# Causal mask of the layer-0 row maxima moved from TensorE mask matmuls into fused add-and-reduce instructions on VectorE

A Trainium2 kernel in raw Bass, reviewed for correctness before it was run.

## The reference

~~~python
import numpy as np
import jax
import jax.numpy as jnp
def _softmax(x, axis=-1):
    return jax.nn.softmax(x, axis=axis)
def _gelu(x):
    return jax.nn.gelu(x, approximate=True)
def _silu(x):
    return jax.nn.silu(x)
def _sigmoid(x):
    return jax.nn.sigmoid(x)
def _layernorm(x, axis=-1, eps=1e-05):
    m = jnp.mean(x, axis=axis, keepdims=True)
    v = jnp.var(x, axis=axis, keepdims=True)
    return (x - m) / jnp.sqrt(v + eps)
def _scatter_add(tgt, idx, src, axis=0):
    return tgt.at[idx].add(src)
def _segment_sum(src, seg, n):
    return jax.ops.segment_sum(src, seg, n)
kernel_name = 'mk_seq_preln_d2_jaxref_r8_5a2305'
def setup_inputs(seed: int=0):
    np.random.seed(seed)
    _w = jnp.asarray
    def _L0_attn_setup():
        import jax, jax.numpy as jnp
        import numpy as np
        NUM_HEADS = 16
        LAMBDA = 0.1
        HADAMARD_SCALE = 0.05
        ROPE_BASE = 10000.0
        def _rope(t):
            hd = t.shape[-1]
            S = t.shape[2]
            half = hd // 2
            inv_freq = 1.0 / ROPE_BASE ** (jnp.arange(half, dtype=jnp.float32) / half)
            ang = jnp.arange(S, dtype=jnp.float32)[:, None] * inv_freq[None, :]
            cos = jnp.cos(ang).astype(t.dtype)
            sin = jnp.sin(ang).astype(t.dtype)
            t1, t2 = (t[..., :half], t[..., half:])
            return jnp.concatenate([t1 * cos - t2 * sin, t2 * cos + t1 * sin], axis=-1)
        def _rotate_half(t):
            half = t.shape[-1] // 2
            return jnp.concatenate([-t[..., half:], t[..., :half]], axis=-1)
        key = jax.random.key(seed)
        ks = jax.random.split(key, 6)
        B, S, D = (2, 256, 128)
        scale = 1.0 / np.sqrt(D).astype(np.float32)
        x = jax.random.normal(ks[0], (B, S, D), jnp.float32)
        Wq = jax.random.normal(ks[1], (D, D), jnp.float32) * scale
        Wk = jax.random.normal(ks[2], (D, D), jnp.float32) * scale
        Wv = jax.random.normal(ks[3], (D, D), jnp.float32) * scale
        Wo = jax.random.normal(ks[4], (D, D), jnp.float32) * scale
        gate_w = jax.random.normal(ks[5], (D // NUM_HEADS,), jnp.float32) * 0.01
        return {'x': x, 'Wq': Wq, 'Wk': Wk, 'Wv': Wv, 'Wo': Wo, 'gate_w': gate_w}
    _L0_attn_in = _L0_attn_setup()
    def _L0_ffn_setup():
        import jax, jax.numpy as jnp
        import numpy as np
        HIDDEN = 128
        INTER = 512
        key = jax.random.key(seed)
        k1, k2, k3, k4, k5 = jax.random.split(key, 5)
        hidden_states = jax.random.normal(k1, (4, 256, HIDDEN), dtype=jnp.float32)
        W1 = jax.random.normal(k2, (HIDDEN, INTER), dtype=jnp.float32) * (1.0 / np.sqrt(HIDDEN))
        b1 = jax.random.normal(k3, (INTER,), dtype=jnp.float32) * 0.02
        W2 = jax.random.normal(k4, (INTER, HIDDEN), dtype=jnp.float32) * (1.0 / np.sqrt(INTER))
        b2 = jax.random.normal(k5, (HIDDEN,), dtype=jnp.float32) * 0.02
        return {'hidden_states': hidden_states, 'W1': W1, 'b1': b1, 'W2': W2, 'b2': b2}
    _L0_ffn_in = _L0_ffn_setup()
    def _L1_attn_setup():
        import jax, jax.numpy as jnp
        import numpy as np
        import math
        H = 16
        EPS = 1e-05
        key = jax.random.key(seed)
        ks = jax.random.split(key, 4)
        B, T, D = (2, 256, 128)
        s = 1.0 / math.sqrt(D)
        return {'x': jax.random.normal(ks[0], (B, T, D), dtype=jnp.float32), 'ln_g': jnp.ones((D,), jnp.float32), 'ln_b': jnp.zeros((D,), jnp.float32), 'Wq': jax.random.normal(ks[1], (D, D), jnp.float32) * s, 'bq': jnp.zeros((D,), jnp.float32), 'Wk': jax.random.normal(ks[2], (D, D), jnp.float32) * s, 'bk': jnp.zeros((D,), jnp.float32), 'Wv': jax.random.normal(ks[3], (D, D), jnp.float32) * s, 'bv': jnp.zeros((D,), jnp.float32)}
    _L1_attn_in = _L1_attn_setup()
    def _L1_ffn_setup():
        import jax, jax.numpy as jnp
        import numpy as np
        DIM = 128
        HIDDEN = 384
        SCALE = 1.0 / 127.0
        def _dequant(w_int, dtype):
            return w_int.astype(dtype) * jnp.asarray(SCALE, dtype)
        key = jax.random.key(seed)
        k_x, k_g, k_u, k_d = jax.random.split(key, 4)
        x = jax.random.normal(k_x, (4, 256, DIM), dtype=jnp.float32)
        w_gate = jax.random.randint(k_g, (HIDDEN, DIM), -127, 128, dtype=jnp.int32)
        w_up = jax.random.randint(k_u, (HIDDEN, DIM), -127, 128, dtype=jnp.int32)
        w_down = jax.random.randint(k_d, (DIM, HIDDEN), -127, 128, dtype=jnp.int32)
        return {'x': x, 'w_gate': w_gate, 'w_up': w_up, 'w_down': w_down}
    _L1_ffn_in = _L1_ffn_setup()
    _d = {'L0_attn_x': _L0_attn_in['x'], 'L0_attn_Wq': _L0_attn_in['Wq'], 'L0_attn_Wk': _L0_attn_in['Wk'], 'L0_attn_Wv': _L0_attn_in['Wv'], 'L0_attn_Wo': _L0_attn_in['Wo'], 'L0_attn_gate_w': _L0_attn_in['gate_w'], 'L0_ffn_W1': _L0_ffn_in['W1'], 'L0_ffn_b1': _L0_ffn_in['b1'], 'L0_ffn_W2': _L0_ffn_in['W2'], 'L0_ffn_b2': _L0_ffn_in['b2'], 'L1_attn_ln_g': _L1_attn_in['ln_g'], 'L1_attn_ln_b': _L1_attn_in['ln_b'], 'L1_attn_Wq': _L1_attn_in['Wq'], 'L1_attn_bq': _L1_attn_in['bq'], 'L1_attn_Wk': _L1_attn_in['Wk'], 'L1_attn_bk': _L1_attn_in['bk'], 'L1_attn_Wv': _L1_attn_in['Wv'], 'L1_attn_bv': _L1_attn_in['bv'], 'L1_ffn_w_gate': _L1_ffn_in['w_gate'], 'L1_ffn_w_up': _L1_ffn_in['w_up'], 'L1_ffn_w_down': _L1_ffn_in['w_down']}
    _x0 = _d['L0_attn_x']
    _d['L0_attn_x'] = jax.random.normal(jax.random.fold_in(jax.random.key(seed), 1), (8, 256, 128), dtype=_x0.dtype)
    del _x0
    return _d
def reference(L0_attn_x, L0_attn_Wq, L0_attn_Wk, L0_attn_Wv, L0_attn_Wo, L0_attn_gate_w, L0_ffn_W1, L0_ffn_b1, L0_ffn_W2, L0_ffn_b2, L1_attn_ln_g, L1_attn_ln_b, L1_attn_Wq, L1_attn_bq, L1_attn_Wk, L1_attn_bk, L1_attn_Wv, L1_attn_bv, L1_ffn_w_gate, L1_ffn_w_up, L1_ffn_w_down):
    def _L0_attn_ref(x, Wq, Wk, Wv, Wo, gate_w):
        import jax, jax.numpy as jnp
        import numpy as np
        NUM_HEADS = 16
        LAMBDA = 0.1
        HADAMARD_SCALE = 0.05
        ROPE_BASE = 10000.0
        def _rope(t):
            hd = t.shape[-1]
            S = t.shape[2]
            half = hd // 2
            inv_freq = 1.0 / ROPE_BASE ** (jnp.arange(half, dtype=jnp.float32) / half)
            ang = jnp.arange(S, dtype=jnp.float32)[:, None] * inv_freq[None, :]
            cos = jnp.cos(ang).astype(t.dtype)
            sin = jnp.sin(ang).astype(t.dtype)
            t1, t2 = (t[..., :half], t[..., half:])
            return jnp.concatenate([t1 * cos - t2 * sin, t2 * cos + t1 * sin], axis=-1)
        def _rotate_half(t):
            half = t.shape[-1] // 2
            return jnp.concatenate([-t[..., half:], t[..., :half]], axis=-1)
        B, S, D = x.shape
        H = NUM_HEADS
        hd = D // H
        def heads(W):
            return (x @ W.T).reshape(B, S, H, hd).transpose(0, 2, 1, 3)
        Q = _rope(heads(Wq))
        K = _rope(heads(Wk))
        V = heads(Wv)
        causal = jnp.tril(jnp.ones((S, S), dtype=bool))
        inv_sqrt_d = 1.0 / jnp.sqrt(jnp.asarray(hd, x.dtype))
        def attend(q, k):
            s = (jnp.einsum('bhsd,bhtd->bhst', q, k) + LAMBDA * jnp.einsum('bhsd,bhtd->bhst', q * q, k * k)) * inv_sqrt_d
            s = jnp.where(causal, s, jnp.asarray(-1000000000.0, s.dtype))
            a = jax.nn.softmax(s, axis=-1)
            return jnp.einsum('bhst,bhtd->bhsd', a, V)
        out1 = attend(Q, K)
        out2 = attend(_rotate_half(Q), _rotate_half(K))
        out = 0.5 * (out1 + out2) + HADAMARD_SCALE * (out1 * out2) * gate_w
        out = out.transpose(0, 2, 1, 3).reshape(B, S, D)
        return out @ Wo.T
    def _L0_ffn_ref(hidden_states, W1, b1, W2, b2):
        import jax, jax.numpy as jnp
        import numpy as np
        HIDDEN = 128
        INTER = 512
        h = jax.nn.relu(jnp.einsum('bsh,hi->bsi', hidden_states, W1) + b1)
        return jnp.einsum('bsi,ih->bsh', h, W2) + b2
    def _L1_attn_ref(x, ln_g, ln_b, Wq, bq, Wk, bk, Wv, bv):
        import jax, jax.numpy as jnp
        import numpy as np
        import math
        H = 16
        EPS = 1e-05
        B, T, D = x.shape
        mu = jnp.mean(x, axis=-1, keepdims=True)
        var = jnp.mean(jnp.square(x - mu), axis=-1, keepdims=True)
        xn = (x - mu) * jax.lax.rsqrt(var + EPS) * ln_g + ln_b
        q = (xn @ Wq + bq).reshape(B, T, H, D // H)
        k = (xn @ Wk + bk).reshape(B, T, H, D // H)
        v = (xn @ Wv + bv).reshape(B, T, H, D // H)
        scale = 1.0 / math.sqrt(D // H)
        attn = jnp.einsum('bnhd,bmhd->bnmh', q, k) * scale
        w = jax.nn.softmax(attn, axis=2)
        y = jnp.einsum('bnmh,bmhd->bnhd', w, v).reshape(B, T, D)
        return y
    def _L1_ffn_ref(x, w_gate, w_up, w_down):
        import jax, jax.numpy as jnp
        import numpy as np
        DIM = 128
        HIDDEN = 384
        SCALE = 1.0 / 127.0
        def _dequant(w_int, dtype):
            return w_int.astype(dtype) * jnp.asarray(SCALE, dtype)
        wg = _dequant(w_gate, x.dtype)
        wu = _dequant(w_up, x.dtype)
        wd = _dequant(w_down, x.dtype)
        gate = jnp.einsum('bsd,hd->bsh', x, wg)
        up = jnp.einsum('bsd,hd->bsh', x, wu)
        h = jax.nn.silu(gate) * up
        return jnp.einsum('bsh,dh->bsd', h, wd)
    x = L0_attn_x
    x = x + _L0_attn_ref(_layernorm(x, axis=-1), L0_attn_Wq, L0_attn_Wk, L0_attn_Wv, L0_attn_Wo, L0_attn_gate_w)
    x = x + _L0_ffn_ref(_layernorm(x, axis=-1), L0_ffn_W1, L0_ffn_b1, L0_ffn_W2, L0_ffn_b2)
    x = x + _L1_attn_ref(_layernorm(x, axis=-1), L1_attn_ln_g, L1_attn_ln_b, L1_attn_Wq, L1_attn_bq, L1_attn_Wk, L1_attn_bk, L1_attn_Wv, L1_attn_bv)
    x = x + _L1_ffn_ref(_layernorm(x, axis=-1), L1_ffn_w_gate, L1_ffn_w_up, L1_ffn_w_down)
    return x
_drawn_inputs = setup_inputs
def setup_inputs(seed=0):
    import zlib
    import numpy as np
    out = dict(_drawn_inputs(seed))
    spreads = {'L1_attn_ln_g': (1.0, 0.2),
     'L1_attn_ln_b': (0.0, 0.1),
     'L1_attn_bq': (0.0, 0.56),
     'L1_attn_bk': (0.0, 2.0),
     'L1_attn_bv': (0.0, 0.1)}
    factors = {'L0_attn_gate_w': 200.0, 'L0_ffn_b1': 3.307}
    for name, (base, spread) in spreads.items():
        noise = np.random.default_rng([zlib.crc32(name.encode()), seed]).standard_normal(out[name].shape)
        drawn = base * np.exp(spread * noise) if base else spread * noise
        out[name] = jnp.asarray(drawn.astype(out[name].dtype))
    for name, factor in factors.items():
        out[name] = (out[name] * factor).astype(out[name].dtype)
    return out
~~~

## The kernel before

This version passed the check below.

Parts that the change does not touch are left out, as marked.

~~~python
from contextlib import ExitStack
import numpy as np
import concourse.bass as bass
from concourse import mybir
ALU = mybir.AluOpType
ACT = mybir.ActivationFunctionType
AX = mybir.AxisListType
F32 = mybir.dt.float32
F16 = mybir.dt.float16
BF16 = mybir.dt.bfloat16
I32 = mybir.dt.int32
U32 = mybir.dt.uint32
P = 128
B, S, D = 8, 256, 128
H, HD = 16, 8
TPB = S // P
INTER = 512
NI = INTER // P
HIDDEN = 384
NG = HIDDEN // P
HC = H // 2
LAM = 0.1
HADAMARD = 0.05
EPS = 1e-5
TWO_ONES = 0x3C003C00
SCALE = 1.0 / 127.0
QSCALE = 1.0 / float(np.sqrt(HD))
MROW = 96
RING = 8
ORDER = tuple((n // B, n % B) for n in range(2 * B))
NPH = len(ORDER)
PV = (6, 10, 14)
M0, M1 = 10, 1
EARLY = 4
TAIL = (("oT0", 1, 3, 6), ("zT", 1, 7, 7), ("wo", 1, 10, 6), ("xT1", 1, 15, 7), ("h0", 2, 3, 7), ("h1", 2, 5, 7),
        ("f", 2, 7, 6), ("xT2", 2, 12, 7), ("qk1", 2, 14, 6), ("v1", 3, 0, 6)), \
       (("oT1", 1, 3, 6), ("xT3", 1, 10, 6), ("gu0", 2, 3, 7), ("gu1", 2, 6, 6), ("gu2", 2, 12, 7), ("dn", 3, 0, 6))
STAGE_A = {4: dict(bn=-16, norm=-16, xT=-15, q=-13, k=-13, v=-10, rot_q=-12, rot_k=-11, sq_q=-11, sq_k=-10, hi=-9, lo=-7),
# ... lines 39 to 41 left out
A_BANK = {4: (6, 6, 7, 6), 5: (6, 6, 7, 6), 6: (6, 6, 7, 6), 7: (6, 7, 6, 7)}
LOADS = {(L, b): (L * B + b - 2, "mid") for L in range(2) for b in range(2, B)}
LOADS.update({(1, 0): (4, "late"), (1, 1): (5, "late")})
def phase(i):
    return ORDER[i] if 0 <= i < NPH else (None, None)
def when(L, b):
    return ORDER.index((L, b))
def bank_uses():
    uses = []
    for b in range(EARLY):
        p = b % 2
        uses += [(-100 + 4 * b + n, k, (name, b)) for n, (name, k) in
                 enumerate((("xT0", p), ("q", 2 + 3 * p), ("k", 3 + 3 * p), ("v0", 4 + 3 * p)))]
    for b, a in STAGE_A.items():
        uses += [(a[step], k, (name, b)) for name, step, k in zip(("xT0", "q", "k", "v0"), ("xT", "q", "k", "v"), A_BANK[b])]
    for i in range(NPH):
        uses += [(H * (i - 1) + M0, 7, ("mr0", i)), (H * i + M1, 7, ("mr1", i))]
        L, b = ORDER[i]
        uses += [(H * (i + off) + s, k, (name, b)) for name, off, s, k in TAIL[L]]
    place, count = {}, [0] * 8
    for _, k, name in sorted(uses):
        count[k] += 1
        place[name] = (k, count[k])
    return place, count
def head_of_slot(s):
    return 2 * (4 * (s // 8) + s % 4) + (s % 8) // 4
def program(nc, x, w0, tab, small, w1, wint, ident, masks, out):
    with ExitStack() as ctx:
        def sb(name, shape, dt=F32):
            return ctx.enter_context(nc.sbuf_tensor(name, shape, dt))
        def sem(name):
            return ctx.enter_context(nc.semaphore(name))
        scr = [nc.dram_tensor("scr0", [B, 2, 4, P, S], F16, kind="Internal").ap(),
               nc.dram_tensor("scr1", [B, 2, 2, P, S], F16, kind="Internal").ap()]
        NS = [4, 2]
        xs = sb("xs", [P, B * TPB, D])
        W0 = sb("W0", [P, 6 * D + INTER + NI * D])
        TAB = sb("TAB", [P, 2, 2 * S])
        SM = sb("SM", [P, 4 * D + NI + 5])
        W1 = sb("W1", [P, 3 * D])
        WI = sb("WI", [P, 3 * HIDDEN], I32)
        IDF = sb("IDF", [P, P])
        MSF = sb("MSF", [P, 3, P])
        MSK = sb("MSK", [P, 3, P], BF16)
        WGU = sb("WGU", [P, 2 * HIDDEN], F16)
        WD = sb("WD", [P, NG, D])
        wq, wrq, wk, wrk, wv, wo = [W0[:, n * D:(n + 1) * D] for n in range(6)]
        wi1 = W0[:, 6 * D:6 * D + INTER]
        wi2 = W0[:, 6 * D + INTER:].rearrange("p (n d) -> p n d", n=NI)
        gate_row, b2_row, bv_row = [SM[:, n * D:(n + 1) * D] for n in range(3)]
        b1_col = SM[:, 4 * D:4 * D + NI]
        g_col, b_col, bq_col, bk_col, bqs_col = [SM[:, 4 * D + NI + n:4 * D + NI + n + 1] for n in range(5)]
        EPSC = sb("EPSC", [P, 3, TPB])
        NMN = sb("NMN", [P, 4, 2, TPB])
        ZO = sb("ZO", [P, 2])
        STAT = sb("STAT", [P, 4, 2, TPB, 6])
        MV = sb("MV", [P, 4, 2, TPB, 2])
        VE = sb("VE", [P, 4, 2, TPB])
        RS = sb("RS", [P, 4, 2, TPB])
        HOLD = sb("HOLD", [P, 1])
        HELD = sb("HELD", [P, H])
        HELN = sb("HELN", [P, 4, 2])
        XN = [[sb(f"XN{n}{p}", [P, TPB, D]) for p in range(2)] for n in range(4)]
        XT = [[sb(f"XT{n}{p}", [P, S]) for p in range(2)] for n in range(3)]
        XHL = [sb(f"XHL{p}", [P, 2, S], F16) for p in range(2)]
        TQ = [sb(f"TQ{p}", [P, 2, 2 * S]) for p in range(2)]
        QR = [sb(f"QR{p}", [P, 2, 2, S]) for p in range(2)]
        PR = [sb(f"PR{p}", [P, 2, 4, S], F16) for p in range(2)]
        QR1 = [sb(f"QR1{p}", [P, 2, S]) for p in range(2)]
        PR1 = [sb(f"PR1{p}", [P, 2, 2, S], F16) for p in range(2)]
        VA = sb("VA", [P, B * TPB, D])
        VP = [sb(f"VP{p}", [P, TPB, H * 32]) for p in range(2)]
        QS = [[sb(f"QS{L}{p}", [P, H, S], F16) for p in range(2)] for L in range(2)]
        KS = [[sb(f"KS{L}{p}", [P, H, S], F16) for p in range(2)] for L in range(2)]
        PB = sb("PB", [P, RING, 2 * S])
        NM = [sb(f"NM{p}", [P, H, 3]) for p in range(2)]
        NMB = [sb(f"NMB{p}", [P, H]) for p in range(2)]
        MT = [[sb(f"MT{p}{c}", [HC, S], F16) for c in range(2)] for p in range(2)]
        OT = [[sb(f"OT{p}{c}", [P, S]) for c in range(2)] for p in range(2)]
        REC = sb("REC", [P, 16, 2])
        Y = sb("Y", [P, TPB * D])
        ZG = sb("ZG", [P, TPB * D])
        Z = sb("Z", [P, TPB * D])
        ZT = sb("ZT", [P, S])
        HR = sb("HR", [P, NI, S])
        TH = [sb(f"TH{j}", [P, S]) for j in range(NG)]
        GA = [sb(f"GA{j}", [P, S]) for j in range(2)]
        HG = sb("HG", [P, NG, S])
        bank = [ctx.enter_context(nc.psum_tensor(f"bank{n}", [P, 512], F32)) for n in range(8)]
        SB_, TB_, VB_ = bank[0:3], bank[3:5], bank[5]
        place, used = bank_uses()
        s_x = [sem(f"x_loaded_{n}") for n in range(4)]
        s_id, s_wqk, s_wv, s_tab = sem("identity_loaded"), sem("w0_qk_loaded"), sem("w0_v_loaded"), sem("rope_tables_loaded")
        s_msf, s_sm, s_w0 = sem("masks_loaded"), sem("small_loaded"), sem("rest_of_w0_loaded")
        s_w1, s_wi = sem("w1_loaded"), sem("wint_loaded")
        s_out = sem("out_stored")
        s_fill = [sem(f"bank{k}_filled") for k in range(8)]
        s_free = [sem(f"bank{k}_emptied") for k in range(8)]
        s_init = [[sem(f"stacks_cleared_{L}{p}") for p in range(2)] for L in range(2)]
        s_ones = [sem("stack_ones_0"), sem("stack_ones_1")]
        s_vz = sem("v_spread_cleared")
        s_v1 = sem("v_spread_ones")
        s_msk = sem("masks_narrowed")
        s_prep = sem("small_prepared")
        s_wprep = sem("weights_prepared")
        s_eps = sem("constants_set")
        s_zo = sem("zero_and_one")
        s_var = [sem(f"variance_{n}") for n in range(4)]
        s_stat = [sem(f"half_stats_{n}") for n in range(4)]
        s_rstd = [sem(f"rstd_{n}") for n in range(4)]
        s_xd = sem("normed_0_first")
        s_xn = [sem(f"normed_{n}") for n in range(4)]
        s_rot = sem("rope_sums")
        s_sq = sem("rope_squares")
        s_hi, s_lo = sem("hi_0"), sem("lo_0")
        s_scr = [[sem(f"scratch_{L}{p}") for p in range(2)] for L in range(2)]
        s_hi1, s_lo1 = sem("hi_1"), sem("lo_1")
        s_st = [[[sem(f"stack_{L}{p}{c}") for c in range(2)] for p in range(2)] for L in range(2)]
        s_s, s_mx = sem("scores"), sem("maxima")
        s_mb = sem("maxima_merged")
        s_mi = [sem(f"maxima_in_{c}") for c in range(2)]
        s_t, s_e, s_cut = sem("shifted_scores"), sem("probs"), sem("probs_masked")
        s_vp, s_pv, s_o = sem("v_spread"), sem("pv_groups"), sem("o_evacuated")
        s_rec = [sem(f"o_reciprocals_{L}") for L in range(2)]
        s_zg, s_z, s_zt = sem("gate_part"), sem("gated"), sem("gatedT")
        s_xb = sem("x_plus_b2")
        s_res = sem("x_plus_attention_1")
        s_hr = sem("ffn0_hidden")
        s_xhi = sem("normedT_3_hi")
        s_th, s_ga = sem("gate_tanh"), sem("gate_silu")
        block = ctx.enter_context(nc.Block())
        def filled(name, b):
            k, n = place[name, b]
            return s_fill[k], n
        def emptied(name, b):
            k, n = place[name, b]
            return s_free[k], n
        def empties(name, b):
            return s_free[place[name, b][0]], 1
        def psum(name, b):
            return bank[place[name, b][0]]
        def xt_(b):
            return xs[:, b * TPB:(b + 1) * TPB, :]
        def va_(b):
            return VA[:, b * TPB:(b + 1) * TPB, :]
        def halves(t):
            return t[:, 0:S].rearrange("q (t d) -> q t d", t=TPB)
        def row(r):
            return r.rearrange("q (o d) -> q o d", o=1).to_broadcast([P, TPB, D])
        @block.sync
        def _(sp):
            x_tiles = x.rearrange("b (t p) d -> p (b t) d", p=P)
            def load_x(n, lo, hi):
                sp.dma_start(xs[:, lo * TPB:hi * TPB], x_tiles[:, lo * TPB:hi * TPB]).then_inc(s_x[n], 16)
            load_x(0, 0, 1)
            sp.dma_start(IDF[:, :], ident).then_inc(s_id, 16)
            sp.dma_start(W0[:, 0:4 * D], w0[:, 0:4 * D]).then_inc(s_wqk, 16)
            load_x(1, 1, 2)
            sp.dma_start(TAB[:, :, :], tab).then_inc(s_tab, 16)
            sp.dma_start(W0[:, 4 * D:5 * D], w0[:, 4 * D:5 * D]).then_inc(s_wv, 16)
            load_x(2, 2, 4)
            sp.dma_start(MSF[:, :, :], masks).then_inc(s_msf, 16)
            load_x(3, 4, 8)
            sp.dma_start(SM[:, :], small).then_inc(s_sm, 16)
# ... lines 206 to 208 left out
            def load_stack(L, b, c):
                p, R = b % 2, NS[L] * HD
                h = R // 2
                cs = slice(HC * c, HC * (c + 1))
                if b < 2:
                    sp.wait_ge(s_init[L][p], 4 if L else 2)
                    sp.wait_ge(s_ones[L], p + 1)
                else:
                    sp.wait_ge(s_t, H * when(L, b - 2) + HC * (c + 1))
                sp.wait_ge(s_scr[L][p], 32 * (b // 2 + 1))
                sq, sk = [scr[L][b:b + 1, n].rearrange("o s (d h) t -> (o s d) h t", h=H) for n in range(2)]
                for dst, src in ((QS[L][p][0:R, cs], sq[:, cs]), (QS[L][p][R:R + h, cs], sq[0:h, cs]),
                                 (KS[L][p][0:h, cs], sk[0:h, cs]), (KS[L][p][h:h + R, cs], sk[:, cs])):
                    sp.dma_start(dst, src).then_inc(s_st[L][p][c], 16)
            def store0(b):
# ... lines 224 to 232 left out
            def load_max(i, c):
                L, b = ORDER[i]
                sp.wait_ge(*emptied(f"mr{c}", i))
                sp.dma_start(QS[L][b % 2][MROW:MROW + 1, HC * c:HC * (c + 1), :], MT[i % 2][c][:, :]).then_inc(s_mi[c], 16)
            def store_out(b):
                sp.wait_ge(*emptied("dn", b))
# ... lines 239 to 274 left out
        def _(pool):
# ... lines 276 to 281 left out
            def rstd(n, b):
                p, chain = b % 2, s_rstd[n]
                pool.wait_ge(s_var[n], b + 1)
                pool.tensor_tensor(VE[:, n, p], MV[:, n, p, :, 1], EPSC[:, 0], ALU.add).then_inc(chain, 1)
                pool.tensor_tensor(NMN[:, n, p], MV[:, n, p, :, 0], EPSC[:, 2], ALU.mult).then_inc(chain, 1)
                pool.wait_ge(chain, 3 * b + 2)
                pool.tensor_tensor(RS[:, n, p], VE[:, n, p], EPSC[:, 1], ALU.pow).then_inc(chain, 1)
            def norm(n, b):
# ... lines 290 to 292 left out
                for t in range(TPB):
                    ins = pool.tensor_scalar(XN[n][p][:, t], xs[:, b * TPB + t], NMN[:, n, p, t:t + 1],
                                             RS[:, n, p, t:t + 1], ALU.add, ALU.mult)
                ins.then_inc(s_xn[n], 1)
            def rotate(b, n):
# ... lines 298 to 300 left out
                p = b % 2
                pool.tensor_tensor(QR[p][:, n, 0], TQ[p][:, n, 0:S], TQ[p][:, n, S:2 * S], ALU.add).then_inc(s_rot, 1)
            def spread_v(i):
                L, b = ORDER[i]
                pool.wait_ge(*emptied(f"v{L}", b))
                if i >= 2:
# ... lines 307 to 312 left out
            def cut(i, s):
                pool.wait_ge(s_e, H * i + s + 1)
                pool.tensor_tensor(HELD[:, s:s + 1], EPSC[:, 0, 0:1], EPSC[:, 0, 0:1], ALU.add)
                r = s % RING
                pr = PB[:, r - 1:r + 1].rearrange("q u (n k) -> q (u n) k", n=2)[:, :, 0:P]
# ... lines 318 to 333 left out
            for i in range(-1, NPH + 3):
                L0, L1, L2 = [phase(i - n)[0] for n in range(3)]
                b1, b2 = [phase(i - n)[1] for n in (1, 2)]
                for s in range(H):
                    if L0 == 0 and s % 2 == 1:
                        cut(i, s)
                    if s == 4 and L1 == 1:
                        pool.wait_ge(*emptied("oT1", b1))
                        pool.tensor_tensor(xt_(b1), xt_(b1), halves(Y), ALU.add).then_inc(s_res, 1)
                    if s == 3 and L1 == 0:
                        pool.wait_ge(*emptied("oT0", b1))
# ... lines 345 to 353 left out
                    if s == 12 and L1 == 0:
                        pool.wait_ge(s_xn[1], b1 + 1)
                        pool.tensor_tensor(xt_(b1), xt_(b1), row(b2_row), ALU.add).then_inc(s_xb, 1)
                    for b, a in STAGE_A.items():
                        if a["norm"] == H * i + s:
# ... lines 359 to 362 left out
                    if i == -1 and s in (7, 13):
                        pool.wait_ge(*((s_vp, 1) if s == 7 else (s_xn[0], 3)))
                        pool.memset(KS[1][s // 13][MROW:P].bitcast(U32), TWO_ONES).then_inc(s_ones[1], 1)
                        pool.wait_ge(s_ones[1], s // 13 + 1)
        @block.scalar
        def _(act):
# ... lines 369 to 378 left out
            def square(b, n):
                p = b % 2
                act.wait_ge(s_rot, 2 * b + n + 1)
                act.activation(QR[p][:, n, 1], QR[p][:, n, 0], ACT.Square,
                               scale=float(np.sqrt(LAM / QSCALE)) if n == 0 else 1.0).then_inc(s_sq, 1)
            def copy_v(b):
                act.wait_ge(*filled("v0", b))
# ... lines 386 to 406 left out
            def exp(i, s):
                act.wait_ge(s_t, H * i + s + 1)
                if 4 * i + s // 4 >= 2:
                    act.wait_ge(s_pv, 4 * i + s // 4 - 1)
                n = 384 if ORDER[i][0] == 0 else 512
                act.activation(PB[:, s % RING, 0:n], TB_[s % 2][:, 0:n], ACT.Exp).then_inc(s_e, 1)
            def row_max(i, c):
                act.wait_ge(*filled(f"mr{c}", i))
                act.copy(MT[i % 2][c][:, :], psum(f"mr{c}", i)[0:HC, 0:S]).then_inc(*empties(f"mr{c}", i))
            def evac_o(i, c):
                act.wait_ge(s_pv, 4 * i + 2 * c + 2)
                act.copy(OT[i % 2][c][:, :], VB_[:, 0:S]).then_inc(s_o, 1)
            for i in range(-1, NPH + 3):
                L1, L2 = [phase(i - n)[0] for n in (1, 2)]
                b1, b2 = [phase(i - n)[1] for n in (1, 2)]
                for s in range(H):
# ... lines 423 to 476 left out
                    if i == -1 and s in (2, 6, 9, 12):
                        n = (2, 6, 9, 12).index(s)
                        cs = slice(HC * (n % 2), HC * (n % 2 + 1))
                        clear(QS[1][n // 2][:, cs], s_init[1][n // 2])
                    if i in (0, 1) and s in (6, 12):
                        cs = slice(HC * (s // 12), HC * (s // 12 + 1))
                        clear(KS[1][i][0:MROW, cs], s_init[1][i])
        @block.vector
        def _(dve):
# ... lines 486 to 501 left out
                dve.wait_ge(s_rstd[0], 3 * b + 3)
                for t in range(TPB):
                    ins = dve.tensor_scalar(XN[0][p][:, t], xs[:, b * TPB + t], MV[:, 0, p, t, 0:1], RS[:, 0, p, t:t + 1],
                                            ALU.subtract, ALU.mult)
                ins.then_inc(s_xd, 1)
            def product(b, n):
                p, name = b % 2, "qk"[n]
                dve.wait_ge(*filled(name, b))
                dve.tensor_tensor(TQ[p][:, n], psum(name, b)[:, :], TAB[:, n], ALU.mult).then_inc(*empties(name, b))
            def low(b):
                p = b % 2
                for n in range(2):
                    dve.wait_ge(s_hi, 2 * b + n + 1)
                    dve.tensor_tensor(PR[p][:, n, 2:4], QR[p][:, n], PR[p][:, n, 0:2], ALU.subtract).then_inc(s_lo, 1)
            dve.wait_ge(s_x[0], 16)
            variance(0, 0)
            dve.memset(KS[0][1][0:MROW, 0:HC].bitcast(U32), 0)
            normalise(0)
            dve.wait_ge(s_x[1], 16)
            variance(0, 1)
            normalise(1)
            dve.memset(KS[0][1][0:MROW, HC:H].bitcast(U32), 0).then_inc(s_init[0][1], 1)
            dve.wait_ge(s_tab, 16)
            for n in range(2):
                product(0, n)
            dve.wait_ge(s_x[2], 16)
            variance(0, 2)
            normalise(2)
            for n in range(2):
                product(1, n)
            low(0)
            variance(0, 3)
            normalise(3)
            for n in range(2):
                product(2, n)
            low(1)
            dve.wait_ge(s_msf, 16)
            dve.tensor_copy(MSK[:, :, :], MSF[:, :, :]).then_inc(s_msk, 1)
            for n in range(2):
                product(3, n)
            low(2)
            low(3)
            def maximum(i, s):
                g = H * i + s
                n, w = (3, 384) if ORDER[i][0] == 0 else (2, 512)
                dve.wait_ge(s_s, g + 1)
                dve.tensor_reduce(NM[i % 2][:, s, 0:n], SB_[g % 3][:, 0:w].rearrange("q (n k) -> q n k", n=n),
                                  AX.X, ALU.max, negate=True).then_inc(s_mx, 1)
                if ORDER[i][0] == 0 and s % HC == HC - 1:
                    dve.wait_ge(s_mx, g + 1)
                    cs = slice(s + 1 - HC, s + 1)
                    dve.tensor_tensor(NMB[i % 2][:, cs], NM[i % 2][:, cs, 1], NM[i % 2][:, cs, 2], ALU.min).then_inc(s_mb, 1)
            def norm_o(L, c):
                o = psum(f"oT{L}", c)[:, :].rearrange("q (n r) -> q n r", r=32)
                dve.wait_ge(*filled(f"oT{L}", c))
                dve.reciprocal(REC[:, :, :], o[:, :, 16:18]).then_inc(s_rec[L], 1)
                dve.wait_ge(s_rec[L], c + 1)
                dve.tensor_tensor(Y[:, :].rearrange("q (n e d) -> q n e d", e=2, d=HD),
                                  o[:, :, 0:16].rearrange("q n (e d) -> q n e d", e=2),
                                  REC[:, :, :].rearrange("q n (e o) -> q n e o", o=1).to_broadcast([P, 16, 2, HD]),
                                  ALU.mult).then_inc(*empties(f"oT{L}", c))
            def add_stream(name, c):
                dve.wait_ge(*filled(name, c))
                dve.tensor_tensor(xt_(c), xt_(c), halves(psum(name, c)), ALU.add).then_inc(*empties(name, c))
            def hidden(c, j):
                m = psum(f"gu{j}", c)
                dve.wait_ge(s_th, NG * c + j + 1)
                dve.scalar_tensor_tensor(out=GA[j % 2][:, :], in0=TH[j][:, :], scalar=1.0, in1=m[:, 0:S],
                                         op0=ALU.add, op1=ALU.mult).then_inc(s_ga, 1)
                dve.wait_ge(s_ga, NG * c + j + 1)
                dve.tensor_tensor(HG[:, j], GA[j % 2][:, :], m[:, S:2 * S], ALU.mult).then_inc(*empties(f"gu{j}", c))
            for i in range(-1, NPH + 3):
                L1, L2, L3 = [phase(i - n)[0] for n in (1, 2, 3)]
                b1, b2, b3 = [phase(i - n)[1] for n in (1, 2, 3)]
                for s in range(H):
                    if i + 1 < NPH:
                        maximum(i + 1, s)
                    if s == 0 and L3 == 0:
                        p = b3 % 2
                        dve.wait_ge(*filled("v1", b3))
                        dve.tensor_tensor(va_(b3), halves(psum("v1", b3)), row(bv_row), ALU.add).then_inc(*empties("v1", b3))
                        dve.wait_ge(s_hi1, b3 + 1)
                        dve.tensor_tensor(PR1[p][:, :, 1], QR1[p][:, :, :], PR1[p][:, :, 0], ALU.subtract).then_inc(s_lo1, 1)
                    if s == 0 and L3 == 1:
                        add_stream("dn", b3)
                    if s == 3 and L1 is not None:
                        norm_o(L1, b1)
                    if s == 5 and L1 == 0:
                        dve.wait_ge(s_zg, b1 + 1)
                        dve.scalar_tensor_tensor(out=Z[:, :], in0=ZG[:, :], scalar=1.0, in1=Y[:, :],
                                                 op0=ALU.add, op1=ALU.mult).then_inc(s_z, 1)
                    if s == 5 and L1 == 1:
                        dve.wait_ge(s_res, b1 + 1)
# ... lines 595 to 635 left out
        def _(pe):
            count = [0] * 8
            def into(name, b):
# ... lines 639 to 643 left out
                return bank[k]
            def fills(name, b):
                return s_fill[place[name, b][0]], 1
            def norm_t(name, n, b):
                m = into(name, b)
                for t in range(TPB):
                    ins = pe.transpose(m[:, t * P:(t + 1) * P], XN[n][b % 2][:, t], IDF[:, :])
                ins.then_inc(*fills(name, b))
            def norm_t0(b):
                if b < EARLY:
                    pe.wait_ge(s_xd, b + 1)
                else:
                    pe.wait_ge(s_xn[0], b + 1 - EARLY)
                norm_t("xT0", 0, b)
            def project(b, n):
                pe.wait_ge(*emptied("xT0", b))
                m = into("qk"[n], b)
                for half, w in enumerate(((wq, wrq), (wk, wrk))[n]):
                    ins = pe.matmul(m[:, half * S:(half + 1) * S], w, XT[0][b % 2][:, :], start=True, stop=True)
                ins.then_inc(*fills("qk"[n], b))
            def project_v(b):
                m = into("v0", b)
                for t in range(TPB):
                    ins = pe.matmul(m[:, t * D:(t + 1) * D], XT[0][b % 2][:, t * P:(t + 1) * P], wv, start=True, stop=True)
                ins.then_inc(*fills("v0", b))
            pe.wait_ge(s_id, 16)
            norm_t0(0)
            pe.wait_ge(s_wqk, 16)
            for b in range(EARLY):
                for n in range(2):
                    project(b, n)
                if b + 1 < EARLY:
                    norm_t0(b + 1)
                if b == 0:
                    pe.wait_ge(s_wv, 16)
                project_v(b)
            pe.wait_ge(s_msk, 1)
            for k in range(3):
                pe.wait_ge(s_free[k], used[k])
            def scores(i, s):
                (L, b), g = ORDER[i], H * i + s
                p = b % 2
                if s % HC == 0:
                    pe.wait_ge(s_st[L][p][s // HC], 64 * (b // 2 + 1))
                if g >= 3:
                    pe.wait_ge(s_mx, g - 2)
                q, k, o = QS[L][p][0:MROW, s], KS[L][p][0:MROW, s], SB_[g % 3]
                if L == 0:
                    pe.matmul(o[:, 0:P], MSK[:, 0], MSK[:, 1], start=True, stop=True)
                    pe.matmul(o[:, 0:P], q[:, 0:P], k[:, 0:P], start=False, stop=True, skip_group_check=True)
                    pe.matmul(o[:, 2 * P:3 * P], MSK[:, 0], MSK[:, 1], start=True, stop=True, skip_group_check=True)
                    ins = pe.matmul(o[:, P:3 * P], q[:, P:2 * P], k[:, :], start=False, stop=True,
                                    skip_group_check=True)
                else:
                    pe.matmul(o[:, 0:S], q[:, 0:P], k[:, :], start=True, stop=True)
                    ins = pe.matmul(o[:, S:2 * S], q[:, P:2 * P], k[:, :], start=True, stop=True)
                ins.then_inc(s_s, 1)
            def max_rows(i, c):
                L, b = ORDER[i]
                if L == 0:
                    pe.wait_ge(s_mb, 2 * b + c + 1)
                else:
                    pe.wait_ge(s_mx, H * i + HC * (c + 1))
                m = into(f"mr{c}", i)
                cs = slice(HC * c, HC * (c + 1))
                pe.transpose(m[0:HC, 0:P], NM[i % 2][:, cs, 0], IDF[:, :])
                pe.transpose(m[0:HC, P:2 * P], NMB[i % 2][:, cs] if L == 0 else NM[i % 2][:, cs, 1],
                             IDF[:, :]).then_inc(*fills(f"mr{c}", i))
            def shifted(i, s):
                (L, b), g = ORDER[i], H * i + s
                if s % HC == 0:
                    pe.wait_ge(s_mi[s // HC], 16 * (i + 1))
                if g >= 2:
                    pe.wait_ge(s_e, g - 1)
                q, k, o = QS[L][b % 2][:, s], KS[L][b % 2][:, s], TB_[s % 2]
                pe.matmul(o[:, 0:S], k[:, 0:P], q[:, :], start=True, stop=True)
                if L == 0:
                    ins = pe.matmul(o[:, S:S + P], k[:, P:2 * P], q[:, P:2 * P], start=True, stop=True)
                else:
                    ins = pe.matmul(o[:, S:2 * S], k[:, P:2 * P], q[:, :], start=True, stop=True)
                ins.then_inc(s_t, 1)
            def pv(i, g):
                L, b = ORDER[i]
                if L == 0:
                    pe.wait_ge(s_cut, HC * b + 2 * g + 2)
                else:
                    pe.wait_ge(s_e, H * i + 4 * g + 4)
                if g == 0:
                    pe.wait_ge(s_vp, i + 1)
                if g % 2 == 0 and 2 * i + g // 2 > 0:
                    pe.wait_ge(s_o, 2 * i + g // 2)
                for kt in range(TPB):
                    for j in range(4):
                        s = 4 * g + j
                        v = VP[i % 2][:, kt, 32 * (8 * (g // 2) + 2 * j + g % 2):][:, 0:32]
                        pr = PB[:, s % RING]
                        if L == 0 and kt == 1:
                            o, pr = VB_[32 * j:32 * j + 32, P:S], pr[:, S:S + P]
                        else:
                            o, pr = VB_[32 * j:32 * j + 32, 0:S], pr[:, kt * S:(kt + 1) * S]
                        ins = pe.matmul(o, v, pr, start=(g % 2 == 0 and kt == 0), stop=True, skip_group_check=True)
                ins.then_inc(s_pv, 1)
            def turn_o(L, c):
                i = when(L, c)
                pe.wait_ge(s_o, 2 * i + 2)
                m = into(f"oT{L}", c)
                for t in range(TPB):
                    for k in range(2):
                        ins = pe.transpose(m[:, (2 * t + k) * P:(2 * t + k + 1) * P],
                                           OT[i % 2][k][:, t * P:(t + 1) * P], IDF[:, :])
                ins.then_inc(*fills(f"oT{L}", c))
            def turn_z(c):
                pe.wait_ge(s_z, c + 1)
                m = into("zT", c)
                for t in range(TPB):
                    ins = pe.transpose(m[:, t * P:(t + 1) * P], Z[:, t * D:(t + 1) * D], IDF[:, :])
                ins.then_inc(*fills("zT", c))
            def project_o(c):
                pe.wait_ge(*emptied("zT", c))
                m = into("wo", c)
                for t in range(TPB):
                    ins = pe.matmul(m[:, t * D:(t + 1) * D], ZT[:, t * P:(t + 1) * P], wo, start=True, stop=True)
                ins.then_inc(*fills("wo", c))
            def ffn0_in(c, h):
                pe.wait_ge(*emptied("xT1", c))
                m = into(f"h{h}", c)
                for j in range(2):
                    n = 2 * h + j
                    ins = pe.matmul(m[:, j * S:(j + 1) * S], wi1[:, n * P:(n + 1) * P], XT[1][c % 2][:, :],
                                    start=True, stop=True)
                ins.then_inc(*fills(f"h{h}", c))
            def ffn0_out(c):
                pe.wait_ge(*emptied("h1", c))
                m = into("f", c)
                for t in range(TPB):
                    for n in range(NI):
                        ins = pe.matmul(m[:, t * D:(t + 1) * D], HR[:, n, t * P:(t + 1) * P], wi2[:, n],
                                        start=(n == 0), stop=(n == NI - 1))
                ins.then_inc(*fills("f", c))
            def project1(c):
                pe.wait_ge(*emptied("xT2", c))
                m = into("qk1", c)
                for n in range(2):
                    ins = pe.matmul(m[:, n * S:(n + 1) * S], W1[:, n * D:(n + 1) * D], XT[2][c % 2][:, :],
                                    start=True, stop=True)
                ins.then_inc(*fills("qk1", c))
            def project1_v(c):
                m = into("v1", c)
                for t in range(TPB):
                    ins = pe.matmul(m[:, t * D:(t + 1) * D], XT[2][c % 2][:, t * P:(t + 1) * P], W1[:, 2 * D:3 * D],
                                    start=True, stop=True)
                ins.then_inc(*fills("v1", c))
            def ffn1_in(c, j):
                if j == 0:
                    pe.wait_ge(*emptied("xT3", c))
                m = into(f"gu{j}", c)
                for n in range(2):
                    w = WGU[:, n * HIDDEN + j * P:n * HIDDEN + (j + 1) * P]
                    for k in range(2):
                        ins = pe.matmul(m[:, n * S:(n + 1) * S], w, XHL[c % 2][:, k], start=(k == 0), stop=(k == 1))
                ins.then_inc(*fills(f"gu{j}", c))
            def ffn1_out(c):
                pe.wait_ge(*emptied("gu2", c))
                m = into("dn", c)
                for t in range(TPB):
                    for n in range(NG):
                        ins = pe.matmul(m[:, t * D:(t + 1) * D], HG[:, n, t * P:(t + 1) * P], WD[:, n],
                                        start=(n == 0), stop=(n == NG - 1))
                ins.then_inc(*fills("dn", c))
            for i in range(-1, NPH + 3):
                L1, L2, L3 = [phase(i - n)[0] for n in (1, 2, 3)]
# ... lines 815 to 864 left out
                    for b, a in STAGE_A.items():
                        if a["xT"] == H * i + s:
                            norm_t0(b)
                        for n in range(2):
                            if a["qk"[n]] == H * i + s:
                                project(b, n)
                        if a["v"] == H * i + s:
                            project_v(b)
def _program_inputs(inputs):
    a = {k: np.asarray(v) for k, v in inputs.items()}
    heads = np.array([head_of_slot(s) for s in range(H)])
    feat = (np.arange(HD)[:, None] + HD * heads[None, :]).reshape(-1)
    rot = ((np.arange(HD)[:, None] + HD // 2) % HD + HD * heads[None, :]).reshape(-1)
    half = HD // 2
    inv = (1.0 / 10000.0 ** (np.arange(half, dtype=np.float32) / np.float32(half))).astype(np.float32)
    ang = np.arange(S, dtype=np.float32)[:, None] * inv[None, :]
    j = np.arange(P) // H
    cos = np.cos(ang).astype(np.float32).T[j % half]
    sin = np.sin(ang).astype(np.float32).T[j % half] * np.where(j < half, -1, 1).astype(np.float32)[:, None]
    qs = np.float32(QSCALE)
    tab = np.stack([np.concatenate([cos * qs, sin * qs], 1), np.concatenate([cos, sin], 1)], 1)
    c = np.ascontiguousarray
    w0 = np.concatenate([a["L0_attn_Wq"][feat].T, a["L0_attn_Wq"][rot].T, a["L0_attn_Wk"][feat].T,
                         a["L0_attn_Wk"][rot].T, a["L0_attn_Wv"].T, a["L0_attn_Wo"].T, a["L0_ffn_W1"],
                         a["L0_ffn_W2"].reshape(NI, P, D).transpose(1, 0, 2).reshape(P, NI * D)], 1)
    def rows(v):
        return np.broadcast_to(v[None, :], (P, D))
    def col(v):
        return v.reshape(-1, P).T
    small = np.concatenate([rows(np.tile(a["L0_attn_gate_w"], H)), rows(a["L0_ffn_b2"]), rows(a["L1_attn_bv"]),
                            rows(a["L1_attn_bv"]), col(a["L0_ffn_b1"]), col(a["L1_attn_ln_g"]), col(a["L1_attn_ln_b"]),
                            col(a["L1_attn_bq"][feat]), col(a["L1_attn_bk"][feat]), col(a["L1_attn_bk"][feat])], 1)
    w1 = np.concatenate([a["L1_attn_Wq"][:, feat], a["L1_attn_Wk"][:, feat], a["L1_attn_Wv"]], 1)
    wint = np.concatenate([a["L1_ffn_w_gate"].T, a["L1_ffn_w_up"].T,
                           a["L1_ffn_w_down"].T.reshape(NG, P, D).transpose(1, 0, 2).reshape(P, NG * D)], 1)
    upper = np.triu(np.ones((P, P), np.float32), 1) * np.float32(-1e30)
    masks = np.stack([np.eye(P, dtype=np.float32), upper, upper.T], 1)
    return {"x": c(a["L0_attn_x"]), "w0": c(w0), "tab": c(tab), "small": c(small), "w1": c(w1), "wint": c(wint),
            "ident": np.eye(P, dtype=np.float32), "masks": c(masks)}
def kernel(**inputs):
    from concourse import bacc
    from concourse.bass_utils import run_bass_kernel_spmd
    nc = bacc.Bacc("TRN2", target_bir_lowering=False, num_devices=1)
    arrays = _program_inputs(inputs)
    args = {n: nc.dram_tensor(f"in_{n}", v.shape, mybir.dt.from_np(v.dtype), kind="ExternalInput").ap()
            for n, v in arrays.items()}
    out = nc.dram_tensor("out_x", (B, S, D), F32, kind="ExternalOutput").ap()
    program(nc, *args.values(), out)
    r = run_bass_kernel_spmd(nc, [{f"in_{n}": v for n, v in arrays.items()}], core_ids=[0])
    return r.results[0]["out_x"]
~~~

## The change

The layer-0 score pass no longer adds the causal mask through two extra bf16 matmuls per head. TensorE writes plain scores, and VectorE adds the fp32 mask, negates and takes the minimum in one `tensor_tensor_reduce` per query block. This yields the negated row maximum directly in two columns of `NM`. The third maximum column, the `NMB` merge, the `MSK` copy and two semaphores go away, so both layers share one wait in `max_rows`.

~~~diff
--- before.py
+++ after.py
@@ -80,10 +80,10 @@
         SM = sb("SM", [P, 4 * D + NI + 5])
         W1 = sb("W1", [P, 3 * D])
         WI = sb("WI", [P, 3 * HIDDEN], I32)
         IDF = sb("IDF", [P, P])
-        MSF = sb("MSF", [P, 3, P])
-        MSK = sb("MSK", [P, 3, P], BF16)
+        MSF = sb("MSF", [P, 2, P])
+        JUNK = sb("JUNK", [P, 2, P])
         WGU = sb("WGU", [P, 2 * HIDDEN], F16)
         WD = sb("WD", [P, NG, D])
         wq, wrq, wk, wrk, wv, wo = [W0[:, n * D:(n + 1) * D] for n in range(6)]
         wi1 = W0[:, 6 * D:6 * D + INTER]
@@ -113,10 +113,9 @@
         VP = [sb(f"VP{p}", [P, TPB, H * 32]) for p in range(2)]
         QS = [[sb(f"QS{L}{p}", [P, H, S], F16) for p in range(2)] for L in range(2)]
         KS = [[sb(f"KS{L}{p}", [P, H, S], F16) for p in range(2)] for L in range(2)]
         PB = sb("PB", [P, RING, 2 * S])
-        NM = [sb(f"NM{p}", [P, H, 3]) for p in range(2)]
-        NMB = [sb(f"NMB{p}", [P, H]) for p in range(2)]
+        NM = [sb(f"NM{p}", [P, H, 2]) for p in range(2)]
         MT = [[sb(f"MT{p}{c}", [HC, S], F16) for c in range(2)] for p in range(2)]
         OT = [[sb(f"OT{p}{c}", [P, S]) for c in range(2)] for p in range(2)]
         REC = sb("REC", [P, 16, 2])
         Y = sb("Y", [P, TPB * D])
@@ -140,9 +139,8 @@
         s_init = [[sem(f"stacks_cleared_{L}{p}") for p in range(2)] for L in range(2)]
         s_ones = [sem("stack_ones_0"), sem("stack_ones_1")]
         s_vz = sem("v_spread_cleared")
         s_v1 = sem("v_spread_ones")
-        s_msk = sem("masks_narrowed")
         s_prep = sem("small_prepared")
         s_wprep = sem("weights_prepared")
         s_eps = sem("constants_set")
         s_zo = sem("zero_and_one")
@@ -157,9 +155,8 @@
         s_scr = [[sem(f"scratch_{L}{p}") for p in range(2)] for L in range(2)]
         s_hi1, s_lo1 = sem("hi_1"), sem("lo_1")
         s_st = [[[sem(f"stack_{L}{p}{c}") for c in range(2)] for p in range(2)] for L in range(2)]
         s_s, s_mx = sem("scores"), sem("maxima")
-        s_mb = sem("maxima_merged")
         s_mi = [sem(f"maxima_in_{c}") for c in range(2)]
         s_t, s_e, s_cut = sem("shifted_scores"), sem("probs"), sem("probs_masked")
         s_vp, s_pv, s_o = sem("v_spread"), sem("pv_groups"), sem("o_evacuated")
         s_rec = [sem(f"o_reciprocals_{L}") for L in range(2)]
@@ -534,24 +531,25 @@
             normalise(3)
             for n in range(2):
                 product(2, n)
             low(1)
-            dve.wait_ge(s_msf, 16)
-            dve.tensor_copy(MSK[:, :, :], MSF[:, :, :]).then_inc(s_msk, 1)
             for n in range(2):
                 product(3, n)
             low(2)
             low(3)
+            dve.wait_ge(s_msf, 16)
             def maximum(i, s):
                 g = H * i + s
-                n, w = (3, 384) if ORDER[i][0] == 0 else (2, 512)
+                m, o = NM[i % 2], SB_[g % 3]
                 dve.wait_ge(s_s, g + 1)
-                dve.tensor_reduce(NM[i % 2][:, s, 0:n], SB_[g % 3][:, 0:w].rearrange("q (n k) -> q n k", n=n),
-                                  AX.X, ALU.max, negate=True).then_inc(s_mx, 1)
-                if ORDER[i][0] == 0 and s % HC == HC - 1:
-                    dve.wait_ge(s_mx, g + 1)
-                    cs = slice(s + 1 - HC, s + 1)
-                    dve.tensor_tensor(NMB[i % 2][:, cs], NM[i % 2][:, cs, 1], NM[i % 2][:, cs, 2], ALU.min).then_inc(s_mb, 1)
+                if ORDER[i][0] == 0:
+                    dve.tensor_tensor_reduce(JUNK[:, 0], o[:, 0:P], MSF[:, 1], -1.0, 3e38, ALU.add, ALU.min,
+                                             accum_out=m[:, s, 0:1])
+                    dve.tensor_tensor_reduce(JUNK[:, :], o[:, P:3 * P].rearrange("q (n k) -> q n k", n=2), MSF[:, :], -1.0,
+                                             3e38, ALU.add, ALU.min, accum_out=m[:, s, 1:2]).then_inc(s_mx, 1)
+                else:
+                    dve.tensor_reduce(m[:, s, 0:2], o[:, :].rearrange("q (n k) -> q n k", n=2), AX.X, ALU.max,
+                                      negate=True).then_inc(s_mx, 1)
             def norm_o(L, c):
                 o = psum(f"oT{L}", c)[:, :].rearrange("q (n r) -> q n r", r=32)
                 dve.wait_ge(*filled(f"oT{L}", c))
                 dve.reciprocal(REC[:, :, :], o[:, :, 16:18]).then_inc(s_rec[L], 1)
@@ -676,9 +674,8 @@
                     norm_t0(b + 1)
                 if b == 0:
                     pe.wait_ge(s_wv, 16)
                 project_v(b)
-            pe.wait_ge(s_msk, 1)
             for k in range(3):
                 pe.wait_ge(s_free[k], used[k])
             def scores(i, s):
                 (L, b), g = ORDER[i], H * i + s
@@ -688,28 +685,21 @@
                 if g >= 3:
                     pe.wait_ge(s_mx, g - 2)
                 q, k, o = QS[L][p][0:MROW, s], KS[L][p][0:MROW, s], SB_[g % 3]
                 if L == 0:
-                    pe.matmul(o[:, 0:P], MSK[:, 0], MSK[:, 1], start=True, stop=True)
-                    pe.matmul(o[:, 0:P], q[:, 0:P], k[:, 0:P], start=False, stop=True, skip_group_check=True)
-                    pe.matmul(o[:, 2 * P:3 * P], MSK[:, 0], MSK[:, 1], start=True, stop=True, skip_group_check=True)
-                    ins = pe.matmul(o[:, P:3 * P], q[:, P:2 * P], k[:, :], start=False, stop=True,
-                                    skip_group_check=True)
+                    pe.matmul(o[:, 0:P], q[:, 0:P], k[:, 0:P], start=True, stop=True)
+                    ins = pe.matmul(o[:, P:3 * P], q[:, P:2 * P], k[:, :], start=True, stop=True)
                 else:
                     pe.matmul(o[:, 0:S], q[:, 0:P], k[:, :], start=True, stop=True)
                     ins = pe.matmul(o[:, S:2 * S], q[:, P:2 * P], k[:, :], start=True, stop=True)
                 ins.then_inc(s_s, 1)
             def max_rows(i, c):
                 L, b = ORDER[i]
-                if L == 0:
-                    pe.wait_ge(s_mb, 2 * b + c + 1)
-                else:
-                    pe.wait_ge(s_mx, H * i + HC * (c + 1))
+                pe.wait_ge(s_mx, H * i + HC * (c + 1))
                 m = into(f"mr{c}", i)
                 cs = slice(HC * c, HC * (c + 1))
                 pe.transpose(m[0:HC, 0:P], NM[i % 2][:, cs, 0], IDF[:, :])
-                pe.transpose(m[0:HC, P:2 * P], NMB[i % 2][:, cs] if L == 0 else NM[i % 2][:, cs, 1],
-                             IDF[:, :]).then_inc(*fills(f"mr{c}", i))
+                pe.transpose(m[0:HC, P:2 * P], NM[i % 2][:, cs, 1], IDF[:, :]).then_inc(*fills(f"mr{c}", i))
             def shifted(i, s):
                 (L, b), g = ORDER[i], H * i + s
                 if s % HC == 0:
                     pe.wait_ge(s_mi[s // HC], 16 * (i + 1))
@@ -897,9 +887,9 @@
     w1 = np.concatenate([a["L1_attn_Wq"][:, feat], a["L1_attn_Wk"][:, feat], a["L1_attn_Wv"]], 1)
     wint = np.concatenate([a["L1_ffn_w_gate"].T, a["L1_ffn_w_up"].T,
                            a["L1_ffn_w_down"].T.reshape(NG, P, D).transpose(1, 0, 2).reshape(P, NG * D)], 1)
     upper = np.triu(np.ones((P, P), np.float32), 1) * np.float32(-1e30)
-    masks = np.stack([np.eye(P, dtype=np.float32), upper, upper.T], 1)
+    masks = np.stack([np.zeros((P, P), np.float32), upper], 1)
     return {"x": c(a["L0_attn_x"]), "w0": c(w0), "tab": c(tab), "small": c(small), "w1": c(w1), "wint": c(wint),
             "ident": np.eye(P, dtype=np.float32), "masks": c(masks)}
 def kernel(**inputs):
     from concourse import bacc
~~~

## The check

The check is the build for the chip, then a run in the instruction-level simulator with its race detector on. The run must end, and the outputs must be finite and agree with the reference within bounds. The ways it can end:

A. it passes
B. a data race: two accesses to the same memory (SBUF, PSUM or DRAM) that nothing orders, a PSUM bank conflict among them
C. a semaphore race: a wait that different increments can meet, or an increment or clear that is not ordered with a wait and can change what the wait sees
D. deadlock or hang: instructions wait on each other for ever, whether the build finds the cycle, the simulator stops, or the run times out
E. NaN or inf turns up in an output or on the way
F. wrong values: finite, but they differ from the reference by more than the check allows
G. a read of memory that was never written or still holds another tile's data, or an access out of bounds
H. the build refuses the kernel: no space, an operand or instruction that the hardware rules do not allow, or a check of the builder such as low-precision accumulation
I. the chip stops the program with an error

## The review, before the run

**Mask and arithmetic.** `masks` is now `[zeros, upper]` stacked on axis 1, shape (128, 2, 128), which matches `MSF`.
- Query block 0 adds `MSF[:, 1]` to `o[:, 0:P]`.
- Query block 1 adds zeros to keys 0–127 and `upper` to keys 128–255.
- With scale -1 after the add, a masked entry becomes about +1e30 and drops out of the minimum. The 3e38 seed is finite in fp32.
- The result is minus the causal maximum, as `NM[..., 0]` and the `NMB` merge gave before. This assumes the scale applies to the sum, not to `in0` alone.

**Shapes and operands.** The first call has three [128,128] operands and the second three [128,2,128]. `accum_out` is [128,1] in both. Each call has one PSUM input and one SBUF input, inside the limit in the Trainium skill's "PSUM — Partial Sum Buffer". `JUNK` is never read.

**Score banks.** Layer 0 now issues two closed `start=True, stop=True` matmuls, on columns 0–127 and 128–383. The second start clears bits, not data, and nothing accumulates afterwards. Columns 384–511 are not read in layer 0. The unmasked scores in `SB_` feed only `maximum`; probabilities come from `TB_` and are still masked by `cut`.

**Semaphore counts.** `s_mx` still rises once per head.
- `scores` waits `s_mx >= g - 2`, so maximum g-3 has finished before its bank is reused.
- `max_rows` waits `H * i + HC * (c + 1)`: 8 for the first half at i=0, 16 for the second.
- The first reduce has no increment, but the second is later on the same engine. `normalise` already relies on a last-instruction increment.

**Removed `s_msk`.** Its data consumer is gone. Banks 0–2 are still guarded by `pe.wait_ge(s_free[k], used[k])`. Banks 3–5 are reached only after maxima, `mr` evacuation and `s_mi`, which follow the early DVE products and ACT copies. `dve.wait_ge(s_msf, 16)` precedes every read of `MSF`.

**`NM` reuse.** `maximum(i+2, s)` waits on `s_s` from scores that PE issues after both `max_rows(i, c)`. This is safe.

**`JUNK`, the doubtful place.** It is one buffer for 8 layer-0 phases × 16 heads × 2 instructions, 256 writes in all.
- Within a head, the first call writes `JUNK[:, 0]` and the second writes `JUNK[:, :]`. They overlap in 128 columns, and no wait or increment stands between them.
- Across heads, DVE waits `s_s >= g + 2` before head g+1. PE gave that after waiting only `s_mx >= g - 1`, which covers maxima up to g-2. Head g's writes are therefore not proved complete by that wait either.
- Within a head, and between most heads, only issue order on one engine separates these writes. The Trainium skill's "VectorE: DVE Perf Modes" says the drain between DVE operations is not a data-visibility fence. The measurement given there is for read-after-write; an in-order pipe may well land two writes in order.

The rest of the kernel avoids this pattern. `HELD` has a column per head, although it is a dummy output. Reuse of a column one phase later is ordered through `s_cut`, `s_pv` and `s_e`; one shared column would not be. Pool also waits on its own `s_xn[1]` before overwriting `xs` that its `norm` has just read. This discipline suggests that a same-engine conflict without a semaphore is reported. All of that evidence comes from Pool, so a detector that trusts DVE write order would let `JUNK` through.

**Other risks.** The builder could refuse this op pair or the 3-D form. The scale order could differ and give wrong maxima. No new cyclic wait appears, since DVE waits only on a load and on scores. The shown code no longer uses the third mask plane; `cut` is partly hidden.

The least trust belongs to the two consecutive `JUNK` outputs in `maximum`.

Chances: A 34%, B 49%, C 1%, D 2%, E 1%, F 5%, G 2%, H 5%, I 1%.

Forecast: B

## The result

The version failed with a data race.

~~~text
RaceCondition: Single-core race (core 0)
WRITE(JUNK) without proper synchronization with prior op WRITE(JUNK) which is DVE instruction #50, but this WRITE is only synchronized with DVE instructions through #45.
Prior Instruction I-2306 : DVE TENSOR_TENSOR_REDUCE_ADD_MIN wait:S[scores]>=1 out=[dt.float32@JUNK_set:[[256, 128], [1, 128]], dt.float32@NM0_set:[[32, 128], [1, 1]]] in=[dt.float32@bank0_set:[[512, 128], [1, 128]], dt.float32@MSF_set+128:[[256, 128], [1, 128]], 300000000000000000000000000000000000000, -1] isa_opcode=174 verify=True op_name=TENSOR_TENSOR_REDUCE_ADD_MIN rd1_en=True subdim=0 shape=CustomDveShape.TTSS imm2=0.0 row=1 perf_max=0 stateful=False 
Current Instruction I-2307 : DVE TENSOR_TENSOR_REDUCE_ADD_MIN out=[dt.float32@JUNK_set:[[256, 128], [1, 256]], dt.float32@NM0_set+1:[[32, 128], [1, 1]]] in=[dt.float32@bank0_set+128:[[512, 128], [1, 256]], dt.float32@MSF_set:[[256, 128], [1, 256]], 300000000000000000000000000000000000000, -1] isa_opcode=174 verify=True op_name=TENSOR_TENSOR_REDUCE_ADD_MIN rd1_en=True subdim=0 shape=CustomDveShape.TTSS imm2=0.0 row=1 perf_max=0 stateful=False 
~~~

## The repair

A later version passed the same check. Against the failing version:

~~~diff
--- before.py
+++ after.py
@@ -76,19 +76,19 @@
         NS = [4, 2]
         xs = sb("xs", [P, B * TPB, D])
         W0 = sb("W0", [P, 6 * D + INTER + NI * D])
         TAB = sb("TAB", [P, 2, 2 * S])
         SM = sb("SM", [P, 4 * D + NI + 5])
         W1 = sb("W1", [P, 3 * D])
         WI = sb("WI", [P, 3 * HIDDEN], I32)
         IDF = sb("IDF", [P, P])
         MSF = sb("MSF", [P, 2, P])
-        JUNK = sb("JUNK", [P, 2, P])
+        JUNK = sb("JUNK", [P, 3, 3, P], BF16)
         WGU = sb("WGU", [P, 2 * HIDDEN], F16)
         WD = sb("WD", [P, NG, D])
         wq, wrq, wk, wrk, wv, wo = [W0[:, n * D:(n + 1) * D] for n in range(6)]
         wi1 = W0[:, 6 * D:6 * D + INTER]
         wi2 = W0[:, 6 * D + INTER:].rearrange("p (n d) -> p n d", n=NI)
         gate_row, b2_row, bv_row = [SM[:, n * D:(n + 1) * D] for n in range(3)]
         b1_col = SM[:, 4 * D:4 * D + NI]
         g_col, b_col, bq_col, bk_col, bqs_col = [SM[:, 4 * D + NI + n:4 * D + NI + n + 1] for n in range(5)]
         EPSC = sb("EPSC", [P, 3, TPB])
@@ -536,21 +536,21 @@
                 product(3, n)
             low(2)
             low(3)
             dve.wait_ge(s_msf, 16)
             def maximum(i, s):
                 g = H * i + s
                 m, o = NM[i % 2], SB_[g % 3]
                 dve.wait_ge(s_s, g + 1)
                 if ORDER[i][0] == 0:
-                    dve.tensor_tensor_reduce(JUNK[:, 0], o[:, 0:P], MSF[:, 1], -1.0, 3e38, ALU.add, ALU.min,
+                    dve.tensor_tensor_reduce(JUNK[:, g % 3, 0], o[:, 0:P], MSF[:, 1], -1.0, 3e38, ALU.add, ALU.min,
                                              accum_out=m[:, s, 0:1])
-                    dve.tensor_tensor_reduce(JUNK[:, :], o[:, P:3 * P].rearrange("q (n k) -> q n k", n=2), MSF[:, :], -1.0,
+                    dve.tensor_tensor_reduce(JUNK[:, g % 3, 1:3], o[:, P:3 * P].rearrange("q (n k) -> q n k", n=2), MSF[:, :], -1.0,
                                              3e38, ALU.add, ALU.min, accum_out=m[:, s, 1:2]).then_inc(s_mx, 1)
                 else:
                     dve.tensor_reduce(m[:, s, 0:2], o[:, :].rearrange("q (n k) -> q n k", n=2), AX.X, ALU.max,
                                       negate=True).then_inc(s_mx, 1)
             def norm_o(L, c):
                 o = psum(f"oT{L}", c)[:, :].rearrange("q (n r) -> q n r", r=32)
                 dve.wait_ge(*filled(f"oT{L}", c))
                 dve.reciprocal(REC[:, :, :], o[:, :, 16:18]).then_inc(s_rec[L], 1)
                 dve.wait_ge(s_rec[L], c + 1)
~~~

## Which parts matter

Each of these was run through the same check:

- only the part of the repair at lines 85 to 85 (from `JUNK = sb("JUNK", [P, 2, P])`) of the failing version: was refused by the build ("AssertionError: custom_op TENSOR_TENSOR_REDUCE_ADD_MIN: free size mismatch: AP[0] has 128 elements per partition, AP[1] has 384 elements per partition /   line 902, in kernel: program(nc, *args.values(), out) /   line 481, in program: @block.vector")
- only the part of the repair at lines 545 to 547 (from `dve.tensor_tensor_reduce(JUNK[:, 0], o[:, 0:P], MSF[:, 1], -1.0, 3e38,`) of the failing version: was refused by the build ("AssertionError: custom_op TENSOR_TENSOR_REDUCE_ADD_MIN: free size mismatch: AP[0] has 128 elements per partition, AP[1] has 1 elements per partition /   line 902, in kernel: program(nc, *args.values(), out) /   line 481, in program: @block.vector")

## Why

The two calls in the layer-0 branch of `maximum` share one output buffer. The first writes `JUNK[:, 0]`, which is elements 0–127 of each partition. The second writes `JUNK[:, :]`, which is elements 0–255, so 128 elements per partition are written twice. Nothing stands between the calls: the first carries no increment, and the only wait, `dve.wait_ge(s_s, g + 1)`, precedes both.

The message fits this pair exactly. The prior instruction has `wait:S[scores]>=1`, reads `bank0` and accumulates into the start of `NM0`. That gives g = 0, which is `maximum(0, 0)`, called in the loop trip i = -1, s = 0. Its output is `[[256, 128], [1, 128]]` on `JUNK`. The current instruction has no wait, its output is `[[256, 128], [1, 256]]` on `JUNK`, and it accumulates into `NM0_set+1`.

The checker says that the second write is synchronized with DVE only through #45, while the first write is #50. It does not take issue order on DVE as order between two writes. It stopped at the first possible pair.

A second conflict of the same kind lies behind it, by count (not run). Head g+1 starts after `s_s >= g + 2`. PE's `scores` gave that increment after `pe.wait_ge(s_mx, g - 2)`, which for head g+1 means `s_mx >= g - 1`. That covers heads up to g-2, so nothing in these waits proves head g's writes to `JUNK` complete.

The repair removes both conflicts. `JUNK` becomes `[P, 3, 3, P]`. Within a head, the first call writes plane 0 and the second writes planes 1 and 2 of slot `g % 3`, so the two outputs no longer overlap.

Across heads, slot `g % 3` returns at head g+3. DVE then waits `s_s >= g + 4`, and PE reached that score after waiting `s_mx >= g + 1`. Head g's second call supplies exactly that increment. The rotation therefore rides on the order that already protects the three score banks, with no new semaphore or wait. This is a real ordering of the reuse, not a way around the checker. The first call of a head still has no increment of its own. The passing run shows that the later DVE call's increment is accepted as covering it.

By the same count, one slot or two would be too few. With two slots, head g+2 has only `s_mx >= g` behind it, which reaches head g-1 (not run).

The partial runs show that the declaration and the index lines need each other. Each alone was refused with a free size mismatch, because the slices and the shape no longer agreed. They do not test the plane split and the `g % 3` rotation separately, so no run settles whether either would suffice alone; by the counts above neither would.

The change of `JUNK` to `BF16` has no part in the ordering. It makes the buffer 2304 bytes per partition instead of 4608. Whether an fp32 buffer of that shape would also fit and pass was not run.

The mask arithmetic, `NM`, the removal of `s_msk` and `s_mb`, and the score matmuls are unchanged by the repair. They passed with it. Waits on the DVE's own semaphore between the calls and between heads would be another cure, at the price of stalls (not run).

## On a chip

Probably only the checker objects: the change adds no reader of `JUNK`, and the maxima go to separate columns of `NM`, so the order in which the two discarded outputs land cannot reach the result. This rests on the code alone; no run on a chip is shown, and the measurement in the Trainium skill's "VectorE: DVE Perf Modes" concerns reads after writes on one engine, not two writes that nobody reads.

## The review in hindsight

The review forecast the right letter and named the right place. The deciding step was "They overlap in 128 columns, and no wait or increment stands between them", which is the pair that the tool reported. The cross-head count against `s_mx` was also correct, and it explains why the repair uses three slots.

There is one omission. "All of that evidence comes from Pool" is true of the examples that the review listed, but it listed none from DVE and kept a large chance for a pass. DVE code waits on its own semaphores too: `dve.wait_ge(s_rec[L], c + 1)` in `norm_o`, `dve.wait_ge(s_ga, NG * c + j + 1)` in `hidden`, and the old `dve.wait_ge(s_mx, g + 1)` before the `NMB` merge. Those order reads after writes rather than two writes, but they show that DVE issue order alone was not relied on there. Weighing them could have raised the confidence in B.

## What to carry to other kernels

When an instruction gains a discarded output, treat the scratch buffer as a real write: list every pair of instructions whose outputs overlap in it, and find the wait or explicit drain that orders each pair, even on one engine such as DVE. The race detector reported two consecutive writes on one engine although nothing reads the buffer. Give calls with no wait between them disjoint slices, and rotate the slots by as many trips as the existing waits need to prove the old write complete, which was three here.
